# A change to a kernel

A Trainium2 kernel in raw Bass. Each change is traced through the code before it is run; then its result is given, and at the end why.

## The inputs

The reference program's inputs, by name, type and shape:

~~~text
L0_attn_x: float32 [4, 2048, 512]
L0_attn_log_tau: float32 [64]
L0_attn_log_dt: float32 []
L0_attn_mix: float32 [512, 64]
L0_attn_D: float32 [512]
L0_attn_norm1_w: float32 [512]
L0_attn_norm1_b: float32 [512]
L0_attn_norm2_w: float32 [512]
L0_attn_norm2_b: float32 [512]
L0_attn_fc1_w: float32 [2048, 512]
L0_attn_fc1_b: float32 [2048]
L0_attn_fc2_w: float32 [512, 2048]
L0_attn_fc2_b: float32 [512]
L0_ffn_w_freq_real: float32 [512, 512]
L0_ffn_w_freq_imag: float32 [512, 512]
L0_ffn_bias: float32 [512]
~~~

## The kernel

This version passes the check below. Parts that the changes do not touch are left out, as marked.

~~~python
from contextlib import ExitStack
import numpy as np
import concourse.bass as bass
from concourse import mybir
ALU = mybir.AluOpType
ACT = mybir.ActivationFunctionType
F32 = mybir.dt.float32
F16 = mybir.dt.float16
I32 = mybir.dt.int32
BF16 = mybir.dt.bfloat16
AX_X = mybir.AxisListType.X
AX_XY = mybir.AxisListType.XY
RMAX = bass.bass_isa.ReduceOp.max
P = 128
BATCH, TIME, C, HID, NST = 4, 2048, 512, 2048, 64
KC = C // P
HC = HID // P
TILES = BATCH * TIME // P
PER_BATCH = TIME // P
GT = 4
GROUPS = TILES // GT
PAIRS = GROUPS // 2
# ... lines 23 to 25 left out
QUADS = GROUPS // 4
# ... lines 27 to 33 left out
REG = 8192
def broadcast_rows(ap, n, parts=P):
    return bass.AP(tensor=ap.tensor, offset=0, ap=[[0, parts], [1, n]])
def build(nc, x, wr, wi, ffn_bias, fc1t, fc2t, fc1b, fc2b, n1w, n1b, n2w, n2b, dskip, mixt, log_tau, log_dt,
# ... lines 38 to 42 left out
    w1_dram = nc.dram_tensor("w1_scratch", (P, 2 * KC * HID), F16, kind="Internal").ap()
    b1n_dram = nc.dram_tensor("b1n_scratch", (1, HID), F32, kind="Internal").ap()
    with ExitStack() as ctx:
        def sb(name, shape, dt):
            return ctx.enter_context(nc.sbuf_tensor(name, shape, dt))
        def sem(name):
            return ctx.enter_context(nc.semaphore(name))
# ... lines 50 to 53 left out
        m_parts = sb("m_parts", [P, 2, KC, C], F16)
# ... lines 55 to 68 left out
        va = sb("va", [P, 10, GT], F32)
# ... lines 70 to 72 left out
        peak_k = sb("peak_k", [P, KC], F32)
        n2ws = sb("n2ws", [P, KC], F32)
        sc = sb("sc", [P, 20 + HC], F32)
        bounds = sb("bounds", [P, 8], F32)
        ubias = sb("ubias", [P, GT], F32)
        b1n = sb("b1n", [P, HC], F32)
        b1p = sb("b1p", [P, HC], F32)
        colsb = sb("colsb", [P, HC + 2 * KC], F32)
        psum = ctx.enter_context(nc.psum_tensor("psum", [P, 8, 512], F32))
        xbuf = [area(i * GT * C, GT * C).rearrange("p (j c) -> p j c", j=GT) for i in range(4)]
        taps_flat = taps[:, :, :, :, :].rearrange("p r t s c -> p (r t s c)")
        one_block = P * 2 * OC
        zt = taps_flat[:, one_block:2 * one_block].rearrange("p (r s k t) -> p r s k t", r=2, s=2, k=KC)
        bias_parts = taps_flat[:, 0:C].bitcast(BF16)
        bias_rows = taps_flat[:, C:C + P].bitcast(BF16)
        bias_rest = taps_flat[:, 2 * C:4 * C].bitcast(F32)
        uring = taps_flat[:, 2 * one_block:4 * one_block].bitcast(F32).rearrange("p (r c) -> p r c", r=GT)
        u_pairs = area(REG, 4 * REG).rearrange("p (b c t) -> p b c t", b=BLOCKS, c=BLK)
        u_flat = area(REG, 4 * REG).bitcast(F16).rearrange("p (n s) -> p s n", s=2)
        pairs = [state_parts[:, :, :].rearrange("p i c -> p (i c)"), taps_flat[:, 2 * C:4 * C]]
# ... lines 93 to 97 left out
        wr_sb, wi_sb, at_re, at_im, m_full = [table(KC, C) for _ in range(5)]
        cos_sb, sin_sb = table(KC, HALF), table(KC, HALF)
# ... lines 100 to 103 left out
        wfull1 = area(3 * REG, REG).rearrange("p (k h) -> p k h", k=KC)
        wsplit = area(4 * REG, REG).bitcast(F16)
        wsplit_k = wsplit.rearrange("p (s k h) -> p s k h", s=2, k=KC)
# ... lines 107 to 120 left out
        w2_full = area(0, REG).rearrange("p (h n) -> p h n", h=HC)
        w2_peak_cols = sc[:, 20:20 + HC]
        w1_sb = area(0, REG).bitcast(F16).rearrange("p (s k h) -> p s k h", s=2, k=KC)
        w2_sb = area(REG, REG).bitcast(F16).rearrange("p (s h n) -> p s h n", s=2, h=HC)
        hid = area(2 * REG, REG).bitcast(F16).rearrange("p (s h t) -> p s h t", s=2, h=HC)
        def buffer(at):
            return area(at, GT * C).rearrange("p (j c) -> p j c", j=GT)
        at3, at4, size = 3 * REG, 4 * REG, GT * C
        rbuf = [buffer(at4), buffer(at3)]
        x2buf = [buffer(at3 + size), buffer(at3 + 2 * size)]
        ybuf = buffer(at4 + size)
        first_y, first_x1 = buffer(2 * REG), buffer(2 * REG + size)
        gt = area(at4 + 2 * size, size).bitcast(F16).rearrange("p (s k t) -> p s k t", s=2, k=KC)
        h32 = area(at4 + 3 * size, size).rearrange("p (r t) -> p r t", r=4)
# ... lines 135 to 140 stand in the diff
            return sc[:, i:i + 1]
        M_BANKS = (0, 4, 6, 0)
        S_U, S_K, S_W1, S_W2, S_H, S_M = range(6)
        C_Y, C_W1, C_2, C_M, C_MIX = range(8, 13)
        C_B = 13
        smalls_loaded = sem("smalls_loaded")
        table_loaded = [sem(f"{n}_loaded") for n in ("wr", "cos", "wi", "sin")]
        fc1_loaded = sem("fc1_loaded")
        w2_raw = [sem(f"w2_raw{i}") for i in range(8)]
        w2_high, w2_low = sem("w2_high"), sem("w2_low")
# ... lines 151 to 158 left out
        bounds_ready, gate, sp_gate = sem("bounds_ready"), sem("gate"), sem("sp_gate")
# ... lines 160 to 174 left out
        first_loaded = [sem(f"first_loaded{j}") for j in range(GT)]
        state_psum, state_scanned, state_mixed = sem("state_psum"), sem("state_scanned"), sem("state_mixed")
        state_high, state_low, state_zero = sem("state_high"), sem("state_low"), sem("state_zero")
        y_psum, y_staged = sem("y_psum"), sem("y_staged")
        y_stored = [[sem(f"y_stored{b}_{i}") for i in range(8 if b < 2 else 1)] for b in range(BLOCKS)]
        w1_loaded, fc2b_loaded = sem("w1_loaded"), sem("fc2b_loaded")
        yg_loaded = sem("yg_loaded")
        r_loaded = [sem("r_loaded0"), sem("r_loaded1")]
        out_stored = [sem("out_stored0"), sem("out_stored1")]
        xm_sum, xm_bn, xm_aggr, xm_var, xm_rstd, xm_coef = [sem(n) for n in
# ... lines 185 to 196 stand in the diff
            step(1, 0, 1)
            with eng.Fori(1, PAIRS - 1) as pair:
                step(2 * pair, pair, 0)
                step(2 * pair + 1, pair, 1)
            step(GROUPS - 2, PAIRS - 1, 0)
            step(GROUPS - 1, PAIRS - 1, 1)
        def low_half(j):
            return pairs[j % 2].rearrange("p (c s) -> p s c", s=2)[:, 0, :]
        def high_half(j):
            return pairs[j % 2].rearrange("p (c s) -> p s c", s=2)[:, 1, :]
        def is_first(g):
            return isinstance(g, int) and g == 0
        def in_drain(n):
            return isinstance(n, int) and n >= DRAIN
        def is_last(g):
            return isinstance(g, int) and g == GROUPS - 1
        def rows(dram, g):
            return dram[bass.ds(g * (GT * P), GT * P), :].rearrange("(j p) c -> p j c", j=GT)
        def each_tile(eng, slot):
# ... lines 216 to 224 left out
            for g in range(GROUPS - 4, GROUPS + LAG):
                step(g, g // 4, g % 4)
        X_RSTD, X_SHIFT = (1, 8), (2, 9)
        DRAIN = TILES - 7
        class Tile:
            def __init__(self, g, quad, q, j, d):
# ... lines 231 to 235 left out
                self.real = not isinstance(g, int) or 0 <= self.g < GROUPS
        def at_least(eng, semaphore, value):
            if not (isinstance(value, int) and value <= 0):
# ... lines 239 to 245 left out
        A_STEPS = ("exp ln e_taps e_out e_in e_tile at0 at1 at2 at3 high0 high1 m0 high2 m1 high3 m2 m3 "
                   "bias").split()
# ... lines 248 to 252 left out
        def _(sp):
# ... lines 254 to 261 left out
            sp.dma_start(colsb[:, 0:HC], fc1b).then_inc(smalls_loaded, 16)
            sp.dma_start(colsb[:, HC:HC + KC], n2w).then_inc(smalls_loaded, 16)
            sp.dma_start(colsb[:, HC + KC:HC + 2 * KC], n2b).then_inc(smalls_loaded, 16)
# ... lines 265 to 278 left out
            sp.wait_ge(prep_a, A["bias"])
# ... lines 280 to 290 left out
            def load(g, quad, q):
                sp.wait_ge(u_norm, 4 * g)
                sp.sem_inc(sp_gate, 1)
# ... lines 294 to 306 left out
            store(GROUPS - 4, QUADS - 1, 0)
            load(GROUPS - 4, QUADS - 1, 0)
            for q in range(1, 4):
                store(GROUPS - 4 + q, QUADS - 1, q)
# ... lines 311 to 357 left out
            sp.wait_ge(y_stored[2][0], 16 * 8)
            for j in range(GT):
                sp.dma_start(first_x1[:, j, :], x1_dram[j * P:(j + 1) * P, :]).then_inc(first_loaded[j], 16)
                sp.dma_start(first_y[:, j, 0:C - BLK], y_dram[j, :, 0:C - BLK]).then_inc(first_loaded[j], 16)
            load_w1(7)
            sp.wait_ge(y_staged, OBLOCKS)
            for i in range(8):
                store_y(BLOCKS - 1, i)
            def load_y(g):
                sp.dma_start(ybuf, y_dram[bass.ds(g * GT, GT), :, :].rearrange("j p c -> p j c"))\
# ... lines 368 to 385 stand in the diff
                sp.dma_start(out[at:at + P, :], x2buf[1][:, j, :]).then_inc(out_stored[1], 16)
            sp.wait_ge(out_stored[0], 16 * PAIRS)
            sp.wait_ge(out_stored[1], 16 * (PAIRS + GT - 1))
        @block.gpsimd
        def _(pool):
            pool.memset(peak[:, :], 0.0).then_inc(pool_set, 1)
            pool.memset(taps_zero, 0.0).then_inc(pool_set, 1)
            pool.memset(mhalf[:, :], -0.5).then_inc(pool_set, 1)
            pool.memset(onehot, 0.0).then_inc(pool_set, 1)
# ... lines 395 to 412 left out
            def x_power(g, q):
                pool.wait_ge(x_var, g + 1)
                at_least(pool, z_ready, 4 * (g - 1))
                power(va[:, X_RSTD[q % 2], :], va[:, 0, :], x_rstd)
# ... lines 417 to 425 left out
            def slot(g, quad, q, j):
                def weigh():
                    t = Tile(g, quad, q, j, -7)
                    if is_last(t.g):
# ... lines 430 to 432 left out
                    elif t.real and not in_drain(t.n):
# ... lines 434 to 438 left out
                draining = isinstance(g, int) and g >= GROUPS
# ... lines 440 to 442 left out
                if j == 0 and before.real:
                    pool.wait_ge(x1_var, before.g + 1)
                    power(va[:, 4, :], va[:, 3, :], x1_rstd)
                if j == 0 and after.real and not is_first(after.g):
                    x_power(after.g, after.q)
                if j == 1 and before.real:
                    pool.wait_ge(v_var, before.g + 1)
                    power(va[:, 6, :], va[:, 5, :], v_rstd)
# ... lines 451 to 479 left out
            def residual(g, par):
                pool.wait_ge(xm_var, g + 1)
                power(va[:, 1, :], va[:, 0, :], xm_rstd)
                for j in range(GT):
                    pool.wait_ge(r_sum, 4 * g + j + 1)
                    pool.tensor_tensor(rbuf[par][:, j, :], rbuf[par][:, j, :], fc2_bias, ALU.add)\
# ... lines 486 to 488 left out
            def step(g, pair, par):
                if not is_first(g):
                    for j in range(GT):
                        pool.wait_ge(z3_ready, 4 * (g - 1) + j + 1)
                        pool.tensor_tensor(x2buf[1 - par][:, j, :], x2buf[1 - par][:, j, :], half_bias[:, :],
                                           ALU.add).then_inc(x2b_ready, 1)
                if not is_last(g):
                    pool.wait_ge(z2_ready, 4 * g + 4)
                    residual(g + 1, 1 - par)
                pool.wait_ge(x2_var, g + 1)
                power(va[:, 4, :], va[:, 3, :], x2_rstd)
            each_group(pool, step)
            for j in range(GT):
                pool.wait_ge(z3_ready, 4 * (GROUPS - 1) + j + 1)
                pool.tensor_tensor(x2buf[1][:, j, :], x2buf[1][:, j, :], half_bias[:, :], ALU.add)\
                    .then_inc(x2b_ready, 1)
        @block.scalar
        def _(act):
# ... lines 507 to 509 left out
            act.activation(tmp_b, tmp_b, ACT.Ln, bias=1.0).then_inc(prep_a, 1)
            act.wait_ge(prep_v, V["dt"])
            act.wait_ge(pool_set, 9)
            act.activation(e_taps, steps, ACT.Exp, scale=neg_a[:, 64:65]).then_inc(prep_a, 1)
            act.activation(e_out, steps, ACT.Exp, scale=neg_a[:, 64:65], bias=neg_a[:, 64:65]).then_inc(prep_a, 1)
            act.activation(e_in, neg_a[:, 0:64], ACT.Exp, scale=left).then_inc(prep_a, 1)
            act.activation(e_tile, neg_a[:, 64:65], ACT.Exp, scale=float(P)).then_inc(prep_a, 1)
            for oc in range(KC):
# ... lines 518 to 521 left out
                act.activation(first_sb[:, 2 * (oc % 2), :], bank(b)[:, 0:HALF], ACT.Copy)
                act.activation(first_sb[:, 2 * (oc % 2) + 1, :], bank(b + 2)[:, 0:HALF], ACT.Copy)\
                   .then_inc(prep_a, 1)
            def m_even(i):
# ... lines 526 to 528 left out
                act.activation(even_sb[:, i % 2, :], bank(M_BANKS[i])[:, 0:HALF], ACT.Copy).then_inc(prep_a, 1)
            def w1_high(k):
                act.activation(wsplit_k[:, 0, k, :], wfull1[:, k, :], ACT.Copy, scale=n2ws[:, k:k + 1])\
# ... lines 532 to 541 left out
            def pair_up(t):
                if isinstance(t.n, int) and t.n == 0:
# ... lines 544 to 546 left out
                act.activation(u_pairs[:, :, :, bass.ds(t.n, 1)],
                               pairs[t.j % 2].bitcast(F32).rearrange("p (b c o) -> p b c o", b=BLOCKS, o=1),
                               ACT.Copy).then_inc(u_paired, 1)
            def slot(g, quad, q, j):
                t = Tile(g, quad, q, j, 1)
                if t.real:
                    act.wait_ge(zt_psum, t.n + 1)
                    at_least(act, ffn_psum, t.n - 1)
                    act.activation(zt[:, t.j % 2, 0, :, :].rearrange("p k t -> p (k t)"), bank(t.j % 2), ACT.Copy)\
                       .then_inc(zt_high, 1)
                t = Tile(g, quad, q, j, 2)
                if t.real:
                    act.wait_ge(x_coef, t.g + 1)
                    at_least(act, zt_psum, t.n - 3)
                    act.activation(ring[:, t.j, :], xbuf[t.q][:, t.j, :], ACT.Identity,
                                   scale=va[:, X_RSTD[t.q % 2], t.j:t.j + 1],
                                   bias=va[:, X_SHIFT[t.q % 2], t.j:t.j + 1]).then_inc(z_ready, 1)
# ... lines 564 to 567 left out
                if t.real:
# ... lines 569 to 573 left out
                    act.activation(high_half(t.j), uring[:, t.j, :], ACT.Copy).then_inc(u_high, 1)
                t = Tile(g, quad, q, j, -6)
                if t.real:
                    act.wait_ge(u_coef, t.g + 1)
                    at_least(act, u_low, t.n - 3)
                    act.activation(uring[:, t.j, :], xbuf[t.q][:, t.j, :], ACT.Identity,
                                   scale=va[:, 7, t.j:t.j + 1], bias=ubias[:, t.j:t.j + 1]).then_inc(u_norm, 1)
                if isinstance(g, int) and (g, j) == (1, 0):
                    act.wait_ge(prep_pe, E["bias3"])
                    act.activation(b1n_row.rearrange("o (b n) -> o b n", b=4), psum[0:1, 4:8, :], ACT.Copy)\
                       .then_inc(prep_a, 1)
            each_tile(act, slot)
            pair_up(Tile(GROUPS - 1, QUADS - 1, 3, GT - 1, 0))
            def state_part(o, i):
# ... lines 588 to 591 left out
                act.activation(dst, src, ACT.Copy).then_inc(state_high, 1)
            def stage_y(blk, o, i):
                act.wait_ge(y_psum, o + 1)
                stage = area(blk * REG, REG).rearrange("p (t c) -> p c t", c=BLK)
                act.activation(stage[:, bass.ds((o - blk * (BLK // OC)) * OC, OC), :],
                               bank(4 + i).rearrange("p (c t) -> p c t", c=OC), ACT.Copy, scale=scale(C_Y))\
                   .then_inc(y_staged, 1)
            def w2_high_part(h):
                act.activation(w2_sb[:, 0, bass.ds(h, 1), :], w2_full[:, bass.ds(h, 1), :], ACT.Copy,
                               scale=scale(S_W2)).then_inc(w2_high, 1)
# ... lines 602 to 615 left out
            quad_of_eights(0, 0, False)
            for blk, a, b in ((0, 1, 4), (1, 4, 8), (2, 8, SPLIT)):
                with act.Fori(a, b) as q:
                    quad_of_eights(blk, q, False)
            for q in range(SPLIT, SPLIT + 4):
                quad_of_eights(q // 4, q, True)
            with act.Fori(SPLIT + 4, OBLOCKS // 4 - 1) as q:
                quad_of_eights(3, q, False)
            quad_of_eights(3, OBLOCKS // 4 - 1, False, last=True)
            def z2(g, j):
# ... lines 626 to 650 stand in the diff
                    if not (is_first(g) and hc < 4):
                        act.wait_ge(h_low, HC * g + hc - 3)
                    act.activation(h32[:, hc % 4, :],
                                   bank(hc % 2), ACT.Gelu, scale=scale(C_W1), bias=b1p[:, hc:hc + 1])\
# ... lines 655 to 672 stand in the diff
            def done(ins, name):
                count[0] += 1
                assert V[name] == count[0], name
                ins.then_inc(prep_v, 1)
                return ins
            def own(name):
                dve.wait_ge(prep_v, V[name])
            dve.wait_ge(smalls_loaded, 16 * N_SMALLS)
            done(dve.scalar_tensor_tensor(out=tmp_a, in0=logs, scalar=-1.0, in1=logs, op0=ALU.mult, op1=ALU.min),
                 "nx")
# ... lines 683 to 692 left out
            done(dve.scalar_tensor_tensor(out=from_state[0:NST, 1, :], in0=e_out[0:NST, :], scalar=big,
                                          in1=from_state[0:NST, 0, :], op0=ALU.mult, op1=ALU.subtract), "q_low")
# ... lines 695 to 698 left out
            for half in range(2):
                ins = dve.scalar_tensor_tensor(out=to_state[:, 1, half * NST:(half + 1) * NST], in0=e_in,
                                               scalar=big, in1=to_state[:, 0, half * NST:(half + 1) * NST],
                                               op0=ALU.mult, op1=ALU.subtract)
# ... lines 703 to 726 left out
            dve.tensor_scalar(scale(S_U), bounds[:, 4:5], 2.0 ** 14, None, ALU.mult)
            dve.tensor_scalar(scale(S_K), bounds[:, 5:6], 2.0 ** 14, None, ALU.mult)
            dve.tensor_scalar(scale(C_MIX), bounds[:, 5:6], 2.0 ** -16, None, ALU.mult)
            done(dve.tensor_scalar(scale(C_Y), bounds[:, 0:1], bounds[:, 1:2], 2.0 ** -28, ALU.mult, ALU.mult),
# ... lines 731 to 733 left out
            dve.tensor_scalar(w1s[:, :], w1s[:, :], scale(S_U), None, ALU.mult)
            done(dve.tensor_scalar(b1s[:, :], b1s[:, :], scale(S_U), None, ALU.mult), "vecs")
# ... lines 736 to 741 left out
            done(dve.scalar_tensor_tensor(out=k_out[:, :, 1, :], in0=k_psum, scalar=k_scale,
                                          in1=k_out[:, :, 0, :], op0=ALU.mult, op1=ALU.subtract), "k_low")
            done(dve.tensor_scalar(mix_s[:, :], mix_s[:, :], scale(C_MIX), None, ALU.mult), "mixw")
            def aggregate(chain, bn_done, aggr_done, g):
                dve.wait_ge(bn_done, g + 1)
                dve.sem_inc(gate, 1)
# ... lines 748 to 760 left out
            def x_variance(g):
                at_least(dve, x_rstd, g)
                variance(0, x_aggr, x_var, va[:, 0, :], g)
            def x_shift(g, q):
                dve.wait_ge(x_rstd, g + 1)
                dve.scalar_tensor_tensor(out=va[:, X_SHIFT[q % 2], :], in0=mv[:, 0, :, 0], scalar=-1.0,
                                         in1=va[:, X_RSTD[q % 2], :], op0=ALU.mult, op1=ALU.mult).then_inc(x_coef, 1)
            def a_transposed(oc):
                dve.wait_ge(prep_a, A[f"at{oc}"])
                b = 4 * (oc % 2)
                for dst, first, psum_term, sign in ((at_re, first_sb[:, 2 * (oc % 2), :], bank(b + 1), 1),
                                                    (at_im, first_sb[:, 2 * (oc % 2) + 1, :], bank(b + 3), -1)):
                    rest = dst[:, oc, C - 1:HALF - 1:-1]
                    if sign > 0:
                        dve.tensor_tensor(dst[:, oc, 0:HALF], first, psum_term[:, 0:HALF], ALU.add)
                        dve.tensor_tensor(rest, first[:, 1:HALF - 1], psum_term[:, 1:HALF - 1], ALU.subtract)
                    else:
                        dve.tensor_tensor(dst[:, oc, 0:HALF], first, psum_term[:, 0:HALF], ALU.subtract)
                        ins = dve.scalar_tensor_tensor(out=rest, in0=psum_term[:, 1:HALF - 1], scalar=-1.0,
                                                       in1=first[:, 1:HALF - 1], op0=ALU.mult, op1=ALU.subtract)
# ... lines 781 to 793 left out
            done(dve.tensor_tensor(peak_k[:, :], peak_k[:, :], colsb[:, HC:HC + KC], ALU.mult), "pkw")
# ... lines 795 to 799 left out
            dve.tensor_scalar(scale(C_W1), bounds[:, 0:1], 2.0 ** -14, None, ALU.mult)
            done(dve.tensor_scalar(n2ws[:, :], colsb[:, HC:HC + KC], bounds[:, 4:5], 2.0 ** 14, ALU.mult, ALU.mult),
# ... lines 802 to 805 left out
            def m_whole(i):
                dve.wait_ge(prep_a, A[f"m{i}"])
                odd = bank(M_BANKS[i] + 1)
                dve.tensor_tensor(m_full[:, i, 0:HALF], even_sb[:, i % 2, :], odd[:, 0:HALF], ALU.add)
                dve.tensor_tensor(m_full[:, i, C - 1:HALF - 1:-1], even_sb[:, i % 2, 1:HALF - 1],
                                  odd[:, 1:HALF - 1], ALU.subtract).then_inc(m_written, 1)
                dve.wait_ge(m_written, i + 1)
                done(peak_of(5 + i, m_full[:, i, :]), f"m{i}")
            def w1_low(k):
                dve.wait_ge(prep_a, A[f"high{k}"])
                done(dve.scalar_tensor_tensor(out=wsplit_k[:, 1, k, :], in0=wfull1[:, k, :],
                                              scalar=n2ws[:, k:k + 1], in1=wsplit_k[:, 0, k, :],
                                              op0=ALU.mult, op1=ALU.subtract), f"low{k}")
# ... lines 819 to 830 left out
            dve.tensor_scalar(scale(S_M), bounds[:, 4:5], 2.0 ** 14, None, ALU.mult)
            dve.tensor_scalar(scale(C_B), bounds[:, 4:5], 2.0 ** 14 * 2 * C, None, ALU.mult)
            done(dve.tensor_scalar(scale(C_M), bounds[:, 0:1], 2.0 ** -14 * 0.5 / C, None, ALU.mult), "scales2")
# ... lines 834 to 836 left out
            done(dve.tensor_scalar(m_flat[:, 0, :], m_src, scale(S_M), None, ALU.mult), "mhigh")
            own("mhigh")
            done(dve.scalar_tensor_tensor(out=m_flat[:, 1, :], in0=m_src, scalar=scale(S_M), in1=m_flat[:, 0, :],
                                          op0=ALU.mult, op1=ALU.subtract), "mlow")
            def v_variance(g, meanwhile):
                dve.wait_ge(x1_rstd, g + 1)
                dve.tensor_tensor(va[:, 5, :], mv[:, 1, :, 1], va[:, 4, :], ALU.mult).then_inc(v_var0, 1)
                at = bass.ds(4 * g, GT)
                dve.tensor_copy(alpha1[:, at], va[:, 4, :])
                dve.wait_ge(v_var0, 3 * g + 1)
                dve.tensor_tensor(va[:, 5, :], va[:, 5, :], va[:, 4, :], ALU.mult).then_inc(v_var0, 1)
                dve.scalar_tensor_tensor(out=beta1[:, at], in0=mv[:, 1, :, 0], scalar=-1.0, in1=va[:, 4, :],
# ... lines 849 to 851 left out
                dve.tensor_scalar(va[:, 5, :], va[:, 5, :], EPS, None, ALU.add).then_inc(v_var, 1)
            def u_coefs(g):
# ... lines 854 to 856 left out
                dve.tensor_tensor(va[:, 7, :], va[:, 4, :], va[:, 6, :], ALU.mult)
                dve.tensor_tensor(ubias[:, :], beta1[:, bass.ds(4 * g, GT)], va[:, 6, :], ALU.mult)\
                   .then_inc(u_coef, 1)
            def zt_low_part(t):
                if t.real:
                    dve.wait_ge(zt_high, t.n + 1)
                    dve.tensor_tensor(zt[:, t.j % 2, 1, :, :].rearrange("p k t -> p (k t)"), bank(t.j % 2),
                                      zt[:, t.j % 2, 0, :, :].rearrange("p k t -> p (k t)"), ALU.subtract)\
                       .then_inc(zt_low, 1)
            def u_low_part(t):
                if t.real:
                    dve.wait_ge(u_high, t.n + 1)
                    dve.tensor_tensor(low_half(t.j), uring[:, t.j, :], high_half(t.j), ALU.subtract)\
                       .then_inc(u_low, 1)
            def drained(t):
                if t.real and in_drain(t.n):
                    if is_last(t.g):
# ... lines 874 to 881 left out
            def split_bias():
                dve.tensor_scalar(bias_rest, half_bias[:, :], scale(C_B), None, ALU.mult).then_inc(bias_parted, 1)
                steps_done = 1
                for at, n in ((slice(0, P), 1), (slice(32, 64), 1), (slice(64, P), 2)):
                    for _ in range(n):
                        if at.start:
                            dve.wait_ge(bias_parted, steps_done)
                            dve.tensor_tensor(bias_rest[at, :], bias_rest[at, :], bias_parts[at, :], ALU.subtract)\
# ... lines 890 to 895 left out
            def slot(g, quad, q, j):
                before, after, later = [Tile(g, quad, q, j, d) for d in (-GT, GT, 2 * GT)]
                t = Tile(g, quad, q, j, -1)
                if t.real:
                    dve.wait_ge(ffn_psum, t.n + 1)
                    dve.scalar_tensor_tensor(out=xbuf[t.q][:, t.j, :], in0=bank(2 + t.j % 2), scalar=scale(C_M),
# ... lines 902 to 904 left out
                if isinstance(g, int) and (g, j) == (-1, 3):
# ... lines 906 to 912 left out
                if j == 0:
                    following = after.real and not is_first(after.g)
# ... lines 915 to 920 left out
                    if before.real:
                        variance(1, x1_aggr, x1_var, va[:, 3, :], before.g)
# ... lines 923 to 926 left out
                elif j == 1:
                    if after.real and not is_first(after.g):
# ... lines 929 to 941 left out
                if is_first(g) and j == 1:
# ... lines 943 to 947 left out
            def scan(o, i):
                dve.wait_ge(state_psum, o + 1)
                at_least(dve, state_low, o - 3)
                dve.tensor_tensor_scan(ring[:, i, :], carry[:, :], bank(i), 0.0, ALU.mult, ALU.add)\
                   .then_inc(state_scanned, 1)
            def low_part(o, i):
# ... lines 954 to 956 left out
                dve.tensor_tensor(dst, src, dst, ALU.subtract).then_inc(state_low, 1)
# ... lines 958 to 962 left out
            def w2_all_peaks():
                dve.wait_ge(w2_peaks, HC + 1)
                peak_of(9, w2_peak_cols)
                done(peak_of(10, b1p[:, :]), "peaks3")
            def w2_scales():
# ... lines 968 to 973 left out
                dve.tensor_scalar(scale(S_W2), bounds[:, 4:5], 2.0 ** 14, None, ALU.mult)
                dve.tensor_scalar(scale(S_H), bounds[:, 5:6], 2.0 ** 14, None, ALU.mult)
                done(dve.tensor_scalar(scale(C_2), bounds[:, 0:1], bounds[:, 1:2], 2.0 ** -28, ALU.mult,
                                       ALU.mult), "scales3")
                own("scales3")
            def w2_low_part(h):
                dve.wait_ge(w2_high, h + 1)
                dve.scalar_tensor_tensor(out=w2_sb[:, 1, bass.ds(h, 1), :], in0=w2_full[:, bass.ds(h, 1), :],
                                         scalar=scale(S_W2), in1=w2_sb[:, 0, bass.ds(h, 1), :],
                                         op0=ALU.mult, op1=ALU.subtract).then_inc(w2_low, 1)
            def quad_of_eights(q, first=False):
                for i in range(4):
# ... lines 986 to 988 left out
                    if isinstance(q, int) and PEAKS <= q < PEAKS + 4 and 4 * (q - PEAKS) + i >= 2:
# ... lines 990 to 994 left out
            dve.tensor_tensor(b1p[:, :], b1n[:, :], colsb[:, 0:HC], ALU.add).then_inc(w2_peaks, 1)
            for q in range(PEAKS, PEAKS + 4):
                quad_of_eights(q)
            for i in range(4):
                scan(4 * SPLIT + i, i)
                low_part(4 * SPLIT + i - 2, (i - 2) % 4)
                if i == 0:
                    w2_peak(HC - 2)
                    w2_peak(HC - 1)
# ... lines 1004 to 1017 left out
            def mixed(g, j, pair, par):
                y = first_y if is_first(g) else ybuf
                if is_first(g):
# ... lines 1021 to 1024 left out
                else:
                    if j == 0:
                        dve.wait_ge(yg_loaded, 16 * g)
                        dve.wait_ge(r_loaded[par], 16 * pair + 16 * par)
                    dve.scalar_tensor_tensor(out=y[:, j, :], in0=rbuf[par][:, j, :],
# ... lines 1030 to 1033 left out
                if j == GT - 1:
                    ins.then_inc(xm_bn, 1)
                    aggregate(0, xm_bn, xm_aggr, g)
                    variance(0, xm_aggr, xm_var, va[:, 0, :], g)
            def mixed_shift(g):
                dve.wait_ge(xm_rstd, g + 1)
                if not is_first(g):
                    dve.wait_ge(z2_ready, 4 * g)
                dve.scalar_tensor_tensor(out=va[:, 2, :], in0=mv[:, 0, :, 0], scalar=-1.0, in1=va[:, 1, :],
                                         op0=ALU.mult, op1=ALU.mult).then_inc(xm_coef, 1)
            def residual(g, j, par):
                y, x1 = (first_y, first_x1) if is_first(g) else (ybuf, rbuf[par])
# ... lines 1046 to 1060 stand in the diff
                                         op0=ALU.mult, op1=ALU.mult).then_inc(x2_coef, 1)
            def x3(g, j, par):
                dve.wait_ge(ffn2_psum, 4 * g + j + 1)
                dve.wait_ge(x2b_ready, 4 * g + j + 1)
                dve.scalar_tensor_tensor(out=x2buf[par][:, j, :], in0=bank(6 + j % 2), scalar=scale(C_M),
                                         in1=x2buf[par][:, j, :], op0=ALU.mult, op1=ALU.add)\
                   .then_inc(x3_ready, 1)
            for j in range(GT):
                dve.wait_ge(first_loaded[j], 32)
                dve.scalar_tensor_tensor(out=first_y[:, j, 0:C - BLK], in0=first_x1[:, j, 0:C - BLK],
                                         scalar=alpha1[:, j:j + 1], in1=first_y[:, j, 0:C - BLK],
                                         op0=ALU.mult, op1=ALU.add).then_inc(first_mixed, 1)
            dve.wait_ge(y_staged, OBLOCKS)
            dve.wait_ge(first_mixed, GT)
            for j in range(GT):
                mixed(0, j, 0, 0)
            mixed_shift(0)
# ... lines 1078 to 1084 stand in the diff
                for hc in range(HC):
                    dve.wait_ge(h_ready, HC * g + hc + 1)
                    dve.tensor_scalar(hid[:, 0, hc, :], h32[:, hc % 4, :], scale(S_H), None, ALU.mult)\
                       .then_inc(h_high, 1)
                    dve.wait_ge(h_high, HC * g + hc + 1)
# ... lines 1090 to 1097 stand in the diff
                        if hc == 6:
# ... lines 1099 to 1108 stand in the diff
                for j in range(GT):
                    dve.wait_ge(fc2_psum, 4 * g + j + 1)
                    dve.wait_ge(r_ready, 4 * g + j + 1)
                    dve.scalar_tensor_tensor(out=x2buf[par][:, j, :], in0=bank(4 + j % 2), scalar=scale(C_2),
                                             in1=rbuf[par][:, j, :], op0=ALU.mult, op1=ALU.add)\
                       .then_inc(x2_ready, 1)
                    dve.wait_ge(x2_ready, 4 * g + j + 1)
                    ins = dve.bn_stats(bn[:, 1, j, :], x2buf[par][:, j, :])
                ins.then_inc(x2_bn, 1)
                aggregate(1, x2_bn, x2_aggr, g)
# ... lines 1119 to 1129 stand in the diff
                if oc == 1:
                    pe.wait_ge(smalls_loaded, 16 * N_SMALLS)
                    pe.wait_ge(prep_a, A["e_taps"])
                    pe.wait_ge(pool_set, 12)
                    mix_c = mix_s[0:NST, :].rearrange("p (o c) -> p c o", c=OC)
                    drow_c = drow.rearrange("p (o c) -> p c o", c=OC)
                    for half in range(2):
                        at = slice(half * (P // 2), (half + 1) * (P // 2))
                        taps_psum = psum[0:OBLOCKS, 6 + half, :].rearrange("p (j c) -> p c j", c=OC)
                        for c in range(OC):
# ... lines 1140 to 1147 left out
                for i, (w, f) in enumerate(((wr_sb, cos_sb), (wi_sb, sin_sb), (wr_sb, sin_sb), (wi_sb, cos_sb))):
# ... lines 1149 to 1153 left out
                    for k in range(KC):
                        last = pe.matmul(bank(4 * (oc % 2) + i)[:, 0:HALF], w[:, k, oc * P:(oc + 1) * P],
                                         f[:, k, :], start=(k == 0), stop=(k == KC - 1))
# ... lines 1157 to 1159 left out
            for i in range(KC):
                if i == 3:
                    pe.wait_ge(prep_v, V["m0"])
                for odd, (a, f) in enumerate(((at_re, cos_sb), (at_im, sin_sb))):
                    for k in range(KC):
                        last = pe.matmul(bank(M_BANKS[i] + odd)[:, 0:HALF], a[:, k, i * P:(i + 1) * P],
                                         f[:, k, :], start=(k == 0), stop=(k == KC - 1))
                last.then_inc(prep_pe, 1)
            def bias(n):
                for k in range(KC):
                    last = pe.matmul(bank(4 + n)[0:1, :], colsb[:, HC + KC + k:HC + KC + k + 1],
                                     wfull1[:, k, n * C:(n + 1) * C], start=(k == 0), stop=(k == KC - 1))
                last.then_inc(prep_pe, 1)
            pe.wait_ge(prep_v, V["m1"])
            bias(0)
            bias(1)
            PASSES = ((0, 0), (0, 1), (1, 0))
            def transposes(dst, src, done):
                for k in range(KC):
                    last = pe.transpose(dst[:, k * P:(k + 1) * P], src[:, k * P:(k + 1) * P], ident[:, :])
                last.then_inc(done, 1)
            def ffn(dst, act_parts, done, bias=False, wait_for_bias=False):
                n = 0
                for k in range(KC):
                    for a, b in PASSES:
                        last = pe.matmul(dst, act_parts[:, a, k, :], m_parts[:, b, k, :], start=(n == 0),
                                         stop=(n == 3 * KC - 1 and not bias))
                        n += 1
                if bias:
# ... lines 1189 to 1194 left out
            def slot(g, quad, q, j):
                t = Tile(g, quad, q, j, 1)
                if t.real:
                    pe.wait_ge(z_ready, t.n + 1)
                    at_least(pe, zt_low, t.n - 1)
                    transposes(bank(t.j % 2), ring[:, t.j, :], zt_psum)
                t = Tile(g, quad, q, j, 0)
                if isinstance(t.n, int) and t.n == 0:
                    pe.wait_ge(prep_v, V["mlow"])
                if t.real:
# ... lines 1205 to 1207 left out
                    ffn(bank(2 + t.j % 2), zt[:, t.j % 2, :, :, :], ffn_psum, bias=True,
                        wait_for_bias=isinstance(t.n, int) and t.n == 0)
                if isinstance(g, int) and g == 0 and j in (0, 1):
                    bias(2 + j)
# ... lines 1212 to 1215 left out
            def states(o, i):
                at_least(pe, state_scanned, o - 3)
                for n, (a, b) in enumerate(PASSES):
                    last = pe.matmul(bank(i), to_state[:, a, :], u_part(o, b, 0, OC * TILES),
                                     start=(n == 0), stop=(n == 2))
                last.then_inc(state_psum, 1)
            def inside(o, i):
                at_least(pe, y_staged, o - 3)
                for c in range(OC):
                    for n, (a, b) in enumerate(PASSES):
                        pe.matmul(bank(4 + i)[:, c * TILES:(c + 1) * TILES], taps[:, i, :, a, c],
                                  u_part(o, b, c, TILES), start=(c == 0 and n == 0), stop=False,
                                  skip_group_check=True)
            def between(o, i):
                pe.wait_ge(state_high, o + 1)
                pe.wait_ge(state_low, o + 1)
                for part in range(2):
                    last = pe.matmul(bank(4 + i), from_state[:, part, :], state_parts[:, i % 2, :], start=False,
                                     stop=(part == 1), skip_group_check=True)
                last.then_inc(y_psum, 1)
            pe.wait_ge(u_paired, TILES)
            for o in range(3):
                states(o, o)
            pe.wait_ge(state_zero, 1)
            for o in range(OBLOCKS):
                if o + 3 < OBLOCKS:
                    states(o + 3, (o + 3) % 4)
                if o in (0, 2):
                    pe.wait_ge(taps_zeroed, 1 + o // 2)
# ... lines 1245 to 1284 stand in the diff
                    n = 0
                    for k in range(KC):
                        for a, b in PASSES:
                            last = pe.matmul(bank(hc % 2), w1_sb[:, a, k, hc * P:(hc + 1) * P], gt[:, b, k, :],
# ... lines 1289 to 1300 stand in the diff
                for j in range(GT):
                    if not (is_first(g) and j < 2):
                        pe.wait_ge(x2_ready, 4 * g + j - 1)
                    n = 0
                    for hc in range(HC):
                        if j == 0:
                            pe.wait_ge(h_low, HC * g + hc + 1)
                        for a, b in PASSES:
                            last = pe.matmul(bank(4 + j % 2), hid[:, a, hc, j * P:(j + 1) * P],
                                             w2_sb[:, b, hc, :], start=(n == 0), stop=(n == 3 * HC - 1))
                            n += 1
# ... lines 1312 to 1321 stand in the diff
    def get(name):
        return np.asarray(inputs["L0_" + name])
    def by_partition(v, n):
        return np.ascontiguousarray(v.reshape(n, P).T)
    turn = np.outer(np.arange(C), np.arange(C)) % C * (2 * np.pi / C)
    arrays = {
        "x": get("attn_x").reshape(TILES * P, C),
        "wr": get("ffn_w_freq_real"), "wi": get("ffn_w_freq_imag"), "ffn_bias": get("ffn_bias"),
        "fc1t": get("attn_fc1_w").T, "fc2t": get("attn_fc2_w").T,
        "fc1b": by_partition(get("attn_fc1_b"), HC), "fc2b": get("attn_fc2_b"),
        "n1w": get("attn_norm1_w"), "n1b": get("attn_norm1_b"),
        "n2w": by_partition(get("attn_norm2_w"), KC), "n2b": by_partition(get("attn_norm2_b"), KC),
# ... lines 1334 to 1346 left out
~~~

## The check

Each version is built for the chip and then run in the instruction-level simulator with its race detector on. The run must end, and the outputs must be finite and agree with the reference within bounds. A version can fail by a data race, a semaphore race, a deadlock, NaN or inf, wrong values, a read of memory that it has not written, or a refusal by the build. The simulator fills memory that was never written with NaN and refuses most reads of bytes that still belong to an earlier tile.

## Change 1, to the kernel above

~~~diff
--- before.py
+++ after.py
@@ -135,6 +135,8 @@
         z3t = area(at3 + 3 * size, size).bitcast(F16).rearrange("p (j s k t) -> p j s k t", j=GT, s=2, k=KC)
         fc2_bias = b1s[:, :]
         z3 = ring
+        z2_parts = taps_flat[:, 0:GT * 2 * C].rearrange("p (j s c) -> p j s c", j=GT, s=2)
+        z3_parts = taps_flat[:, GT * 2 * C:2 * GT * 2 * C].rearrange("p (j s c) -> p j s c", j=GT, s=2)
         def bank(i):
             return psum[:, i, :]
         def scale(i):
@@ -185,12 +187,12 @@
                                                             ("xm_sum", "xm_bn", "xm_aggr", "xm_var", "xm_rstd",
                                                              "xm_coef")]
         r_sum, r_ready, z2_ready = sem("r_sum"), sem("r_ready"), sem("z2_ready")
-        gt_psum, gt_high, gt_low = sem("gt_psum"), sem("gt_high"), sem("gt_low")
+        z2_high, z2_low, gt_turned = sem("z2_high"), sem("z2_low"), sem("gt_turned")
         fc1_psum, h_ready, h_high, h_low = sem("fc1_psum"), sem("h_ready"), sem("h_high"), sem("h_low")
         fc2_psum, x2_ready = sem("fc2_psum"), sem("x2_ready")
         x2_bn, x2_aggr, x2_var, x2_rstd, x2_coef = [sem(n) for n in
                                                     ("x2_bn", "x2_aggr", "x2_var", "x2_rstd", "x2_coef")]
-        z3_ready, z3t_psum, z3t_high, z3t_low = [sem(n) for n in ("z3_ready", "z3t_psum", "z3t_high", "z3t_low")]
+        z3_ready, z3_high, z3_low, z3t_turned = [sem(n) for n in ("z3_ready", "z3_high", "z3_low", "z3t_turned")]
         x2b_ready, ffn2_psum, x3_ready = sem("x2b_ready"), sem("ffn2_psum"), sem("x3_ready")
         def each_group(eng, step):
             step(0, 0, 0)
@@ -368,18 +370,42 @@
                   .then_inc(yg_loaded, 16)
             def load_r(g, par):
                 sp.dma_start(rbuf[par], rows(x1_dram, g)).then_inc(r_loaded[par], 16)
+            def turn_z2(g, j):
+                sp.wait_ge(z2_low, 4 * g + j + 1)
+                sp.sem_inc(sp_gate, 1)
+                sp.dma_start_transpose(gt[:, :, :, j * P:(j + 1) * P].rearrange("p s k t -> p (s k) t"),
+                                       z2_parts[:, j, :, :].rearrange("p s c -> p (s c)")).then_inc(gt_turned, 16)
+            def turn_z3(g, j):
+                sp.wait_ge(z3_low, 4 * g + j + 1)
+                if not is_first(g):
+                    sp.wait_ge(ffn2_psum, 4 * (g - 1) + j + 1)
+                sp.sem_inc(sp_gate, 1)
+                sp.dma_start_transpose(z3t[:, j, :, :, :].rearrange("p s k t -> p (s k) t"),
+                                       z3_parts[:, j, :, :].rearrange("p s c -> p (s c)")).then_inc(z3t_turned, 16)
+            for j in range(GT):
+                turn_z2(0, j)
             sp.wait_ge(y_stored[BLOCKS - 1][0], 16 * 8)
             def step(g, pair, par):
                 if not is_last(g):
-                    sp.wait_ge(gt_psum, 4 * g + 4)
+                    sp.wait_ge(z2_low, 4 * g + 4)
                     load_y(g + 1)
                     if not is_first(g):
                         sp.wait_ge(x2_ready, 4 * g)
                     load_r(g + 1, 1 - par)
                 if not is_first(g):
+                    for j in range(GT):
+                        turn_z3(g - 1, j)
+                if not is_last(g):
+                    sp.wait_ge(fc1_psum, HC * g + HC)
+                    sp.sem_inc(sp_gate, 1)
+                    for j in range(GT):
+                        turn_z2(g + 1, j)
+                if not is_first(g):
                     sp.wait_ge(x3_ready, 4 * g)
                     sp.dma_start(rows(out, g - 1), x2buf[1 - par]).then_inc(out_stored[1 - par], 16)
             each_group(sp, step)
+            for j in range(GT):
+                turn_z3(GROUPS - 1, j)
             for j in range(GT):
                 sp.wait_ge(x3_ready, TILES - GT + j + 1)
                 at = (TILES - GT + j) * P
@@ -626,25 +652,25 @@
                 act.wait_ge(xm_coef, g + 1)
                 act.wait_ge(r_sum, 4 * g + j + 1)
                 y = first_y if is_first(g) else ybuf
+                if not is_first(g):
+                    act.wait_ge(gt_turned, 16 * (4 * (g - 1) + j + 1))
+                act.activation(z2_parts[:, j, 0, :], y[:, j, :], ACT.Identity,
+                               scale=va[:, 1, j:j + 1], bias=va[:, 2, j:j + 1]).then_inc(z2_high, 1)
+                act.wait_ge(z2_high, 4 * g + j + 1)
                 act.activation(y[:, j, :], y[:, j, :], ACT.Identity,
                                scale=va[:, 1, j:j + 1], bias=va[:, 2, j:j + 1]).then_inc(z2_ready, 1)
-            def g_high(g, j):
-                act.wait_ge(gt_psum, 4 * g + j + 1)
-                act.activation(gt[:, 0, :, j * P:(j + 1) * P], bank(2 + j % 2).rearrange("p (k t) -> p k t", k=KC),
-                               ACT.Copy).then_inc(gt_high, 1)
             def z3_norm(g, par, j):
                 if j == 0:
                     act.wait_ge(x2_coef, g + 1)
+                if not is_first(g):
+                    act.wait_ge(z3t_turned, 16 * (4 * (g - 1) + j + 1))
+                    act.wait_ge(z3_low, 4 * (g - 1) + j + 1)
+                act.activation(z3_parts[:, j, 0, :], x2buf[par][:, j, :], ACT.Identity,
+                               scale=va[:, 4, j:j + 1], bias=va[:, 5, j:j + 1]).then_inc(z3_high, 1)
                 act.activation(z3[:, j, :], x2buf[par][:, j, :], ACT.Identity,
                                scale=va[:, 4, j:j + 1], bias=va[:, 5, j:j + 1]).then_inc(z3_ready, 1)
-            def z3_high(g, j):
-                act.wait_ge(z3t_psum, 4 * g + j + 1)
-                act.activation(z3t[:, j, 0, :, :].rearrange("p k t -> p (k t)"), bank(2 + j % 2), ACT.Copy)\
-                   .then_inc(z3t_high, 1)
             for j in range(GT):
                 z2(0, j)
-            for j in range(GT):
-                g_high(0, j)
             def step(g, pair, par):
                 for hc in range(HC):
                     act.wait_ge(fc1_psum, HC * g + hc + 1)
@@ -655,18 +681,11 @@
                        .then_inc(h_ready, 1)
                     if hc < GT and not is_first(g):
                         z3_norm(g - 1, 1 - par, hc)
-                    if hc in (3, 5, 7, 9) and not is_first(g):
-                        z3_high(g - 1, (hc - 3) // 2)
                     if 10 <= hc < 14 and not is_last(g):
                         z2(g + 1, hc - 10)
-                if not is_last(g):
-                    for j in range(GT):
-                        g_high(g + 1, j)
             each_group(act, step)
             for j in range(GT):
                 z3_norm(GROUPS - 1, 1, j)
-            for j in range(GT):
-                z3_high(GROUPS - 1, j)
         @block.vector
         def _(dve):
             count = [0]
@@ -1046,15 +1065,17 @@
                 dve.scalar_tensor_tensor(out=rbuf[par][:, j, :], in0=y[:, j, :],
                                          scalar=beta1[:, bass.ds(4 * g + j, 1)], in1=x1[:, j, :],
                                          op0=ALU.add, op1=ALU.add).then_inc(r_sum, 1)
-            def g_low(g, j):
-                dve.wait_ge(gt_high, 4 * g + j + 1)
-                dve.tensor_tensor(gt[:, 1, :, j * P:(j + 1) * P], bank(2 + j % 2).rearrange("p (k t) -> p k t", k=KC),
-                                  gt[:, 0, :, j * P:(j + 1) * P], ALU.subtract).then_inc(gt_low, 1)
-            def z3_low(g, j):
-                dve.wait_ge(z3t_high, 4 * g + j + 1)
-                dve.tensor_tensor(z3t[:, j, 1, :, :].rearrange("p k t -> p (k t)"), bank(2 + j % 2),
-                                  z3t[:, j, 0, :, :].rearrange("p k t -> p (k t)"), ALU.subtract)\
-                   .then_inc(z3t_low, 1)
+            def z2_split(g, j):
+                y = first_y if is_first(g) else ybuf
+                dve.wait_ge(z2_high, 4 * g + j + 1)
+                dve.wait_ge(z2_ready, 4 * g + j + 1)
+                dve.tensor_tensor(z2_parts[:, j, 1, :], y[:, j, :], z2_parts[:, j, 0, :], ALU.subtract)\
+                   .then_inc(z2_low, 1)
+            def z3_split(g, j):
+                dve.wait_ge(z3_high, 4 * g + j + 1)
+                dve.wait_ge(z3_ready, 4 * g + j + 1)
+                dve.tensor_tensor(z3_parts[:, j, 1, :], z3[:, j, :], z3_parts[:, j, 0, :], ALU.subtract)\
+                   .then_inc(z3_low, 1)
             def x2_shift(g):
                 dve.wait_ge(x2_rstd, g + 1)
                 dve.scalar_tensor_tensor(out=va[:, 5, :], in0=mv[:, 1, :, 0], scalar=-1.0, in1=va[:, 4, :],
@@ -1078,7 +1099,7 @@
             for j in range(GT):
                 residual(0, j, 0)
             for j in range(GT):
-                g_low(0, j)
+                z2_split(0, j)
             def step(g, pair, par):
                 if not is_first(g):
                     x2_shift(g - 1)
@@ -1090,8 +1111,8 @@
                     dve.scalar_tensor_tensor(out=hid[:, 1, hc, :], in0=h32[:, hc % 4, :], scalar=scale(S_H),
                                              in1=hid[:, 0, hc, :], op0=ALU.mult, op1=ALU.subtract)\
                        .then_inc(h_low, 1)
-                    if hc in (3, 5, 7, 9) and not is_first(g):
-                        z3_low(g - 1, (hc - 3) // 2)
+                    if 1 <= hc < 5 and not is_first(g):
+                        z3_split(g - 1, hc - 1)
                     if not is_last(g):
                         if 1 <= hc < 5:
                             mixed(g + 1, hc - 1, pair + par, 1 - par)
@@ -1099,10 +1120,11 @@
                             mixed_shift(g + 1)
                         if 6 <= hc < 10:
                             residual(g + 1, hc - 6, 1 - par)
-                for j in range(GT):
-                    if not is_last(g):
-                        g_low(g + 1, j)
-                    if not is_first(g):
+                        if hc >= 11:
+                            for j in ((hc - 11,) if hc < HC - 1 else ()):
+                                z2_split(g + 1, j)
+                if not is_first(g):
+                    for j in range(GT):
                         x3(g - 1, j, 1 - par)
                 if not (isinstance(g, int) and g < 2):
                     dve.wait_ge(out_stored[par], 16 * pair)
@@ -1119,11 +1141,10 @@
                 variance(1, x2_aggr, x2_var, va[:, 3, :], g)
             each_group(dve, step)
             x2_shift(GROUPS - 1)
-            for j in range(GT + 2):
-                if j < GT:
-                    z3_low(GROUPS - 1, j)
-                if j >= 2:
-                    x3(GROUPS - 1, j - 2, 1)
+            for j in range(GT):
+                z3_split(GROUPS - 1, j)
+            for j in range(GT):
+                x3(GROUPS - 1, j, 1)
         @block.tensor
         def _(pe):
             for oc in range(KC):
@@ -1245,40 +1266,14 @@
                 pe.wait_ge(taps_loaded[o % 4], 32 * (o // 4) + 32)
                 inside(o, o % 4)
                 between(o, o % 4)
-            def turn_z2(g, j):
-                pe.wait_ge(z2_ready, 4 * g + j + 1)
-                if is_first(g):
-                    if j >= 2:
-                        pe.wait_ge(gt_low, 4 * g + j - 1)
-                elif j < 2:
-                    if isinstance(g, int) and g == 1:
-                        pe.wait_ge(gt_low, j + 3)
-                    else:
-                        pe.wait_ge(z3t_low, 4 * (g - 2) + j + 3)
-                else:
-                    pe.wait_ge(gt_low, 4 * g + j - 1)
-                transposes(bank(2 + j % 2), (first_y if is_first(g) else ybuf)[:, j, :], gt_psum)
-            def turn_z3(g, j):
-                pe.wait_ge(z3_ready, 4 * g + j + 1)
-                if j < 2 and is_last(g):
-                    pe.wait_ge(z3t_low, 4 * (g - 1) + j + 3)
-                elif j < 2:
-                    pe.wait_ge(gt_low, 4 * g + j + 7)
-                else:
-                    pe.wait_ge(z3t_low, 4 * g + j - 1)
-                transposes(bank(2 + j % 2), z3[:, j, :], z3t_psum)
             def second_ffn(g, j):
-                pe.wait_ge(z3t_high, 4 * g + j + 1)
-                pe.wait_ge(z3t_low, 4 * g + j + 1)
+                pe.wait_ge(z3t_turned, 16 * (4 * g + j + 1))
                 if not (is_first(g) and j < 2):
                     pe.wait_ge(x3_ready, 4 * g + j - 1)
                 ffn(bank(6 + j % 2), z3t[:, j, :, :, :], ffn2_psum)
-            for j in range(GT):
-                turn_z2(0, j)
             pe.wait_ge(w1_loaded, 16 * 8)
             def step(g, pair, par):
-                pe.wait_ge(gt_high, 4 * g + 4)
-                pe.wait_ge(gt_low, 4 * g + 4)
+                pe.wait_ge(gt_turned, 16 * (4 * g + 4))
                 for hc in range(HC):
                     if not (is_first(g) and hc < 2):
                         pe.wait_ge(h_ready, HC * g + hc - 1)
@@ -1289,12 +1284,8 @@
                                              start=(n == 0), stop=(n == 3 * KC - 1))
                             n += 1
                     last.then_inc(fc1_psum, 1)
-                    if hc in (3, 5, 7, 9) and not is_first(g):
-                        turn_z3(g - 1, (hc - 3) // 2)
-                for j in range(GT):
-                    if not is_last(g):
-                        turn_z2(g + 1, j)
-                    if not is_first(g):
+                if not is_first(g):
+                    for j in range(GT):
                         second_ffn(g - 1, j)
                 if is_first(g):
                     pe.wait_ge(w2_low, HC)
@@ -1312,10 +1303,7 @@
                     last.then_inc(fc2_psum, 1)
             each_group(pe, step)
             for j in range(GT):
-                turn_z3(GROUPS - 1, j)
-                if j >= 1:
-                    second_ffn(GROUPS - 1, j - 1)
-            second_ffn(GROUPS - 1, GT - 1)
+                second_ffn(GROUPS - 1, j)
 def kernel(**inputs):
     import concourse.bacc as bacc
     from concourse.bass_utils import run_bass_kernel_spmd
~~~

### Trace

1. Hunks in order.
 - Views: `z2_parts` = `taps_flat[:, 0:4096]`, `z3_parts` = `taps_flat[:, 4096:8192]`, both F16, j by s by c.
 - Semaphores: `gt_psum/high/low` become `z2_high`, `z2_low`, `gt_turned`; `z3t_psum/high/low` become `z3_high`, `z3_low`, `z3t_turned`.
 - SP: new `turn_z2` and `turn_z3` DMA transposes into `gt` and `z3t`, +16 each; four `turn_z2(0, j)` before the `y_stored[3]` wait; new waits in `step`; a tail of four `turn_z3`.
 - ACT: `z2` and `z3_norm` write the high halves as well; `g_high` and `z3_high` are removed.
 - DVE: `z2_split` and `z3_split` write the low halves; calls move to hc 11..14 and hc 1..4; the tail is reordered.
 - PE: transposes through banks 2 and 3 are removed; `second_ffn` waits on `z3t_turned`, `step` on `gt_turned`.

2. Do the new views fit? The stage view puts OC columns of TILES = 64 in a 512-wide bank, so OC = 8 and `one_block` = 128*2*8 = 2048. `uring` ends at 4 blocks = 8192 elements. `z3_parts` ends at 4*2*512*2 = 8192. It fits exactly.

3. Who used those bytes before? PE reads `taps[:, i]` in `inside`. ACT writes `z2_parts` in `z2(0, 0)` after `xm_coef` 1. DVE raises that only after `dve.wait_ge(y_staged, OBLOCKS)`, which needs every `y_psum`, and hence every `inside`. Every taps load was awaited by PE through `taps_loaded`. The old contents are dead.

4. Are the transposes legal? The source is F16, [128, 1024], in SBUF; the destination is SBUF, [128, 8, 128]. In `gt` the k step is 512 and the s step is 4*512 = 2048, so `(s k)` merges. In `z3t[:, j]` the k step is 128 and the s step 512, which also merges. The Trainium skill's DMA page asks for a HWDGE issuer, a 2-byte dtype, a partition count that is a multiple of 16, 32-byte alignment and an SBUF destination. SP issues them, offsets j*128*2 = 256 bytes are aligned, and the only printed transposing stream is SP's. No refusal is found here.

5. Is `gt` free at the first transposes? It lies at 4*REG + 2*size, beyond stage block 3, which ends at 4*REG. Its u data was read by PE before `y_psum` 64, which precedes `z2_low`. `z3t` lies at 3*REG + 3*size, inside stage block 3. Its first transpose follows `sp.wait_ge(y_stored[BLOCKS - 1][0], 16 * 8)`. Both close.

6. Can the loops deadlock? Trip g = 1.
 - SP waits `z2_low` 8, reached by `z2_split(1, 3)` in DVE step 0 at hc 14. That needs ACT's `z2(1, 3)` at hc 13, which needs `r_sum` 8 from DVE hc 9.
 - SP loads y(2), waits `x2_ready` 4, loads r(2), then waits `z3_low` 1..4. DVE gives those at hc 1..4 of step 1; ACT supplies `z3_norm(0, hc)` at hc 0..3.
 - SP then waits `fc1_psum` 32 and issues `turn_z2(2, j)` after `z2_low` 9..12. PE meanwhile runs `second_ffn(0, j)` on transposes already issued. `x3_ready` 2 frees bank 6 for j = 2, and DVE reaches `x3(0, 0)` after hc 15.
 - Last trip: both the load and `turn_z2` are skipped by `is_last`; the tail `turn_z3(15, j)` needs `z3_low` 61..64, raised after the DVE loop, and `ffn2_psum` 57..60, raised in the last PE step.
 No cycle appears.

7. Are the sources overwritten too early? In `z2`, ACT waits `z2_high` 4g+j+1 before the in-place normalisation of y, so the first read has ended. `z2_split` waits both counts before reading both operands. `load_y(g + 1)` follows `z2_low` 4g+4, so y is no longer read. `z3_norm` waits `z3_low` of the previous group before rewriting `ring`. Pool's in-place add on `x2buf` waits `z3_ready`, raised by the later of two ACT instructions on ACT's FIFO queue. These are closed by those waits.

8. Is `gt` overwritten while PE reads it? `sp.wait_ge(fc1_psum, HC * g + HC)` puts every fc1 read of group g first. For `z3t`, `ffn2_psum` 4(g-1)+j+1 puts the previous read of slot j first. Closed.

9. Do the counts on `gt_turned` name particular transfers? PE waits 16*(4g+4), the sum of everything issued so far, since group g+1 is issued only after `fc1_psum` 16g+16. ACT's intermediate wait 16*(4(g-1)+j+1), say 16 for z2(1, 0), comes at hc 10 of step 0. ACT has by then waited `fc1_psum` 11, which PE raised after `gt_turned` 64. All four transposes had landed, so the low threshold is already covered.

10. Is the same true of `z3t_turned`? ACT's wait in `z3_norm(1, 0)` is 16, in step 2 after `fc1_psum` 33. PE had finished `second_ffn(0, 3)` in step 1 with its wait for 64, so that one is covered as well.

11. PE's own wait is `pe.wait_ge(z3t_turned, 16 * (4 * g + j + 1))`. In step 1, `second_ffn(0, 0)` waits 16, then j = 1 waits 32, j = 2 waits 48, j = 3 waits 64. SP issues the four transposes for group 0 in `for j in range(GT): turn_z3(g - 1, j)`. Between transposes 0 and 1 SP waits only `z3_low` 2 and bumps `sp_gate`. Does `z3_low` 2 require transpose 0 to have landed? It comes from `z3_split(0, 1)`, which needs `z3_high` 2 and `z3_ready` 2. For g = 0 ACT's `z3_norm` has no wait on `z3t_turned` at all. So transposes 0 to 3 may be in flight together on one semaphore.

12. Does one queue make 16 mean transpose 0? The Trainium skill's DMA page says completion is not FIFO per issuing engine, and that two DMAs in flight sharing one semaphore can meet a wait for the earlier one with the later one's engine completions. So 16 can be made of some of transpose 0's increments and some of transpose 1's. PE then reads `z3t[:, 0]` before it has landed everywhere. Does PE's position rescue it? PE reaches the wait after its fc1 loop, which needs `h_ready` 30 at hc 15; that orders PE after DVE's splits, but nothing among these orders it after any transpose landing.

13. A middle trip, g = 8 in `second_ffn(7, j)`: thresholds 464, 480, 496, 512. `turn_z3(7, 1)` waits `ffn2_psum` 26 for the old group, which says nothing of transpose (7, 0). The tail has the same form: 976, 992, 1008 and 1024 for group 15, with all four outstanding. Only the fourth wait of each group is unambiguous.

14. Contrast with the transfers left alone: `first_loaded[j]` has one semaphore per j and waits for the full 32, `yg_loaded` has one transfer outstanding, and the final `out_stored` waits take totals. None of those needs a partial count among transfers in flight.

15. Values: high is F16 of the normalised value, low is the F32 value minus high, and `PASSES` reads the same (s, k, t) layout. No wrong value arises if ordering holds.

16. Weighing: space, layout, bank use, the `gt_turned` chain and the loop order close. The fault is the intermediate `z3t_turned` thresholds in `second_ffn`, first met in step 1. The ambiguous wait is in the ordering itself on every schedule; the stale read behind it is only possible. The forecast is a semaphore race on `z3t_turned`.

Verdict before the run: it fails with a semaphore race (chance of passing: 15 in 100).

### Result

The version failed with a semaphore race.

~~~text
SemaphoreRace: PE (I-10216) waits for semaphore $238 z3t_turned >= 16, which can be met by SP (I-547) (incremented it to 16) and also by SP (I-556) (incremented it to 64): on hardware the wait may pass after either.
~~~

## Trying a fix

Steps 11 and 12 found this: the PE wait, `z3t_turned >= 16`, is the first one in `second_ffn`; SP's I-547 and I-556, reaching 16 and 64, belong to group 0's transposes. The repair must wait for whole-group totals; ACT's partial thresholds get the same, needing no new semaphore.

~~~diff
--- before.py
+++ after.py
@@ -654,5 +654,5 @@
                 y = first_y if is_first(g) else ybuf
                 if not is_first(g):
-                    act.wait_ge(gt_turned, 16 * (4 * (g - 1) + j + 1))
+                    act.wait_ge(gt_turned, 16 * (4 * g))
                 act.activation(z2_parts[:, j, 0, :], y[:, j, :], ACT.Identity,
                                scale=va[:, 1, j:j + 1], bias=va[:, 2, j:j + 1]).then_inc(z2_high, 1)
@@ -664,5 +664,5 @@
                     act.wait_ge(x2_coef, g + 1)
                 if not is_first(g):
-                    act.wait_ge(z3t_turned, 16 * (4 * (g - 1) + j + 1))
+                    act.wait_ge(z3t_turned, 16 * (4 * g))
                     act.wait_ge(z3_low, 4 * (g - 1) + j + 1)
                 act.activation(z3_parts[:, j, 0, :], x2buf[par][:, j, :], ACT.Identity,
@@ -1268,5 +1268,5 @@
                 between(o, o % 4)
             def second_ffn(g, j):
-                pe.wait_ge(z3t_turned, 16 * (4 * g + j + 1))
+                pe.wait_ge(z3t_turned, 16 * (4 * g + 4))
                 if not (is_first(g) and j < 2):
                     pe.wait_ge(x3_ready, 4 * g + j - 1)
~~~

Each wait now counts every transpose of its group. The next group's increments follow `ffn2_psum` or `fc1_psum`, which PE raises only after its own total wait, so they are ordered after the counted ones. SP can issue all four `turn_z3` without the current group's `second_ffn`, so no cycle appears. The remaining risk is a second fault that the early stop hid, in the Fori trips or the transposed values. Chance of passing: 82 in 100.

The patched version passed the check.

The run confirms that whole-group totals cure the reported race; it was not run on a chip. PE's totals add more order than needed: `second_ffn(g, 0)` loses its overlap with transposes 1 to 3. "must wait for whole-group totals" is false: a semaphore per slot would do. "Each wait now counts every transpose of its group" is false for ACT, whose waits count through the previous group. The two ACT edits were not tested alone.

## Why change 1 failed

The rule is the Trainium skill's DMA page's: completion is not FIFO per issuing engine, and a later DMA's engine increments can fill the count awaited for an earlier one.

Before the change, `z3t_high` and `z3t_low` were raised by ACT and DVE instructions, one per tile in queue order, so a partial count named its tile.

A chip could be harmed: PE could read part of `z3t[:, 0]` before it lands (not run).

The trace in hindsight. The forecast was right, and for the right cause. Steps 11 and 12 decided it.

Step 6 is false in "`x3_ready` 2 frees bank 6 for j = 2": `second_ffn(0, 2)` waits `4 * g + j - 1` = 1, so the count is `x3_ready` 1. Nothing in the verdict rests on it.

Step 13's thresholds recount to 464 to 512 and 976 to 1024, as stated. The result settles the doubt about the wait for 16. The runs do not settle step 10, which argues that ACT's partial waits on `z3t_turned` are covered: the patched version raises these to totals. PE had already waited for those totals before the events that let ACT arrive there. The trace named no second fault, and the patched version met none.

To carry over. When compute-engine work with a count per tile is replaced by several DMAs on one semaphore, check for each intermediate threshold whether every later DMA's increments are ordered after that wait, or after the increments that the wait counts. If some are ordered after neither, and the waiting engine does not already know that the counted ones have landed (as ACT did in step 9), give each outstanding slot its own semaphore, hold the later DMA back until the counted ones have landed, or let the wait take the total of all the DMAs that can be in flight by then.
